# A change to a kernel

A Trainium2 kernel in raw Bass. Each change is traced through the code before it is run; then its result is given, and at the end why.

## The inputs

The reference program's inputs, by name, type and shape:

~~~text
x: float32 [8, 512, 256]
ctx_1024: float32 [8, 512, 256]
mask_BxS2_ff0: float32 [8, 512]
mask_Bx1xS_if1: int32 [8, 1, 512]
g_xattn: float32 [2]
g_ffn: float32 [2]
L0_xattn_Wq: float32 [256, 256]
L0_xattn_bq: float32 [256]
L0_xattn_Wk: float32 [256, 256]
L0_xattn_bk: float32 [256]
L0_xattn_Wv: float32 [256, 256]
L0_xattn_bv: float32 [256]
L0_xattn_Wp: float32 [256, 256]
L0_xattn_bp: float32 [256]
L0_ffn_gate_weight: float32 [32, 256]
L0_ffn_gate_up_proj: float32 [32, 384, 256]
L0_ffn_down_proj: float32 [32, 256, 192]
L1_xattn_Wq: float32 [256, 256]
L1_xattn_bq: float32 [256]
L1_xattn_Wk: float32 [256, 256]
L1_xattn_bk: float32 [256]
L1_xattn_Wv: float32 [256, 256]
L1_xattn_bv: float32 [256]
L1_xattn_Wo: float32 [256, 256]
L1_xattn_bo: float32 [256]
L1_ffn_wg: float32 [256, 8]
L1_ffn_w1: float32 [8, 256, 1024]
L1_ffn_b1: float32 [8, 1024]
L1_ffn_w2: float32 [8, 1024, 256]
L1_ffn_b2: float32 [8, 256]
~~~

## The kernel

This version passes the check below. Parts that the changes do not touch are left out, as marked.

~~~python
from contextlib import ExitStack
import concourse.bass as bass
from concourse import mybir
from concourse.alu_op_type import AluOpType as ALU
F32 = mybir.dt.float32
BF16 = mybir.dt.bfloat16
U32 = mybir.dt.uint32
I32 = mybir.dt.int32
ACT = mybir.ActivationFunctionType
AX = mybir.AxisListType
P = 128
B, S, D = 8, 512, 256
T = B * S
# ... lines 14 to 35 left out
def sb(c, ctx, name, shape, dt=F32):
    return ctx.enter_context(c.nc.sbuf_tensor(name, shape, dt))
class Semaphores:
# ... lines 39 to 45 left out
    def __exit__(self, *_):
# ... lines 47 to 50 left out
def wait(eng, sem, value):
    if isinstance(value, int) and value <= 0:
        return
    eng.wait_ge(sem, value)
# ... lines 55 to 58 left out
def pipeline(eng, n_items, prologue, iteration):
    prologue((0, 0))
    iteration((0, 0), (0, 1))
    with eng.Fori(1, n_items // 2) as it:
        iteration((it - 1, 1), (it, 0))
        iteration((it, 0), (it, 1))
    iteration((n_items // 2 - 1, 1), None)
def constants(c, g_xattn, g_ffn, table, rows1, x1, x3):
# ... lines 67 to 69 left out
    c.before = sb(c, ctx, "before", [P, P], BF16)
# ... lines 71 to 82 left out
    c.lanes = sb(c, ctx, "lanes", [P, P], BF16)
    c.tok1 = sb(c, ctx, "tok1", [P, 1])
# ... lines 85 to 89 left out
    with ExitStack() as tmp:
        ii = sb(c, tmp, "ii", [P, 1024], I32)
        empty = sb(c, tmp, "empty", [P, SPARE // P, W1])
        sem = lambda n: tmp.enter_context(nc.semaphore(n))
# ... lines 94 to 97 left out
        def _(sp):
# ... lines 99 to 104 left out
        def _(act):
# ... lines 106 to 108 left out
        def _(dve):
# ... lines 110 to 112 left out
            dve.tensor_copy(empty[:, :, D:D + 1], ii[:, 200:200 + SPARE // P].unsqueeze(2)).then_inc(empty_set, 1)
# ... lines 114 to 118 left out
            dve.tensor_copy(c.lanes[:, :], ii[:, 256:256 + P])
            dve.tensor_copy(c.tile_no[:, :], ii[:, 512:512 + NT * (SLOTS // P)])
            dve.tensor_copy(c.tok1[:, :], ii[:, 384:385])
# ... lines 122 to 128 left out
        def _(pool):
# ... lines 130 to 154 left out
                                   base=0, pattern=[[-1, P]], channel_multiplier=1)
            pool.affine_select(out=c.before[:, :], in_=c.before[:, :], compare_op=ALU.is_gt, fill=0.0,
                               base=0, pattern=[[1, P]], channel_multiplier=-1)
            pool.affine_select(out=c.hide_st[:, :], in_=c.hide_st[:, :], compare_op=ALU.is_ge, fill=HIDDEN,
                               base=0, pattern=[[1, P]], channel_multiplier=-1)
            pool.affine_select(out=c.hide_max[:, :], in_=c.hide_max[:, :], compare_op=ALU.is_ge, fill=HIDDEN,
                               base=0, pattern=[[-1, P]], channel_multiplier=1).then_inc(tables, 1)
            pool.wait_ge(tables, 2)
N_BANK = 2
N_MX, N_ST = 2, 3
# ... lines 165 to 171 stand in the diff
    36: ("shift", 1, 0, 0, 0), 39: ("o", 0, 1, 0, 0), 40: ("y", -1, 0, 0, 1), 41: ("y", -1, 1, 0, 0),
    43: ("v", 2, 1, 0, 1), 45: ("lg", -1, 0, 0, 0), 47: ("v", 2, 1, 1, 1), 51: ("q", 3, 0, 0, 1), 52: ("rank", -1, 0, 0, 0),
# ... lines 174 to 184 stand in the diff
    banks = {}
    for h in range(0, HEADS, 2):
        u = NT * h
        banks[u] = ((h, 0, 0), (h, 2, P))
        banks[u + 2] = ((h, 3, 0),)
        banks[u + 3] = ((h, 1, 0), (h + 1, 1, 2 * P))
        banks[u + 5] = ((h + 1, 0, 0), (h + 1, 2, P))
        banks[u + 7] = ((h + 1, 3, 0),)
    return banks
def score_banks(packed):
# ... lines 195 to 206 left out
def attention(c, layer, x_in, ctx_in, mask, wq, bq, wk, bk, wv, bv, wp, bp, wroute, x_out, rows,
# ... lines 208 to 210 left out
    E = E0 if layer == 0 else E1
# ... lines 212 to 221 left out
    HALF = HEADS // 2
# ... lines 223 to 233 left out
    with ExitStack() as ctx:
        t_ = lambda name, shape, dt=F32: sb(c, ctx, f"{name}_{layer}", shape, dt)
        phase_sems = ctx.enter_context(Semaphores(nc))
        sem = lambda n: phase_sems(f"{n}_{layer}")
# ... lines 238 to 256 left out
        on = t_("on", [P, NT, D])
# ... lines 258 to 265 left out
        N_ROW = 2 if layer else 1
        rowb = [t_(f"rowb{i}", [P, NT, W]) for i in range(N_ROW)]
        lgs, ex, rep = t_("lgs", [P, NT, E]), t_("ex", [P, NT, E]), t_("rep", [P, NT, E])
        lmx, rec = t_("lmx", [P, NT]), t_("rec", [P, NT])
        v8, k8 = t_("v8", [P, NT, 8]), t_("k8", [P, NT, 8])
        i8 = t_("i8", [P, NT, 8], U32)
        i8f = t_("i8f", [P, NT, 8])
        sel = t_("sel", [P, NSEL, NT, E], BF16)
        selsum = t_("selsum", [P, NT, E])
        pos, okay = t_("pos", [P, NSEL, NT, E]), t_("okay", [P, NSEL, NT, E])
        base = t_("base", [P, NSEL, E])
        idx = [t_(f"idx{i}", [P, NT, 8], U32) for i in range(2)]
        if layer == 0:
            lo_u, hi_u = t_("lo_u", [P, NT, 8], U32), t_("hi_u", [P, NT, 8], U32)
            lo_f, hi_f = t_("lo_f", [P, NT, 8]), t_("hi_f", [P, NT, 8])
            lo1 = [t_(f"lo1_{i}", [P, 8, P], BF16) for i in range(2)]
            hv = [t_(f"hv{i}", [P, 8, N_HI], BF16) for i in range(2)]
            listed, part_ = t_("listed", [P, NT, N_HI]), t_("part_", [P, NT, N_HI])
            found, missing = t_("found", [P, N_HI]), t_("missing", [P, N_HI])
        if layer:
            mask3 = t_("mask3", [P, B * S], BF16)
            maskc = t_("maskc", [P, B * NT])
        bank_ = lambda n: ctx.enter_context(nc.psum_tensor(f"{n}_{layer}", [P, 512], F32))
        work = [bank_(f"work{i}") for i in range(N_BANK)]
        mxb = [bank_(f"mxb{i}") for i in range(N_MX)]
        stb = [bank_(f"stb{i}") for i in range(N_ST)]
        ob = bank_("ob")
        with ExitStack() as tmp:
            w_in, b_in, stack_ones, w_t, w_put, w_ones, bv_rdy, bv_out, w_chain, b_chain, m_out, m_t, m_rdy, zeroed = (
                tmp.enter_context(nc.semaphore(f"{n}_{layer}")) for n in
                ("w_in", "b_in", "stack_ones", "w_t", "w_put", "w_ones", "bv_rdy", "bv_out", "w_chain", "b_chain", "m_out",
# ... lines 297 to 300 left out
            if layer == 0:
                route_nat = pt[0:E0, 0, 0:D]
                mrow = pt[0:B, 1, 0:S]
                mparts = parts[0:B, 0, 0:3, 0, :]
            else:
                nat = [pt[:, i, 0:NC * D].rearrange("p (c n) -> p c n", c=NC) for i in range(4)]
                mrow_i = kst[1][0:3, :, :].rearrange("p h s -> p (h s)").bitcast(I32)
                mcol_i = xT[0:B * NT, 0, 0:P].bitcast(I32)
                mcol = xT[0:B * NT, 1, 0:P]
# ... lines 310 to 313 left out
            def _(sp):
# ... lines 315 to 330 left out
                ones = m3T[0][0:3, :].unsqueeze(1).to_broadcast([3, HEADS, S])
# ... lines 332 to 341 left out
            def _(pe):
# ... lines 343 to 347 left out
                else:
                    for m, bank in enumerate((work[0], work[1], mxb[0], mxb[1])):
                        for co in range(NC):
                            for ci in range(NC):
                                last = pe.transpose(bank[:, ci * D + co * P:ci * D + (co + 1) * P],
# ... lines 353 to 355 left out
                    pe.transpose(stb[0][:, 0:B * NT], mcol, c.ident[0:B * NT, 0:B * NT]).then_inc(w_t, 1)
# ... lines 357 to 361 left out
            def _(dve):
# ... lines 363 to 374 left out
                dve.tensor_copy(bv3, bv_s[:, :].unsqueeze(2).to_broadcast([P, NC, 3])).then_inc(bv_rdy, 1)
                if layer == 0:
                    dve.tensor_scalar(mrow, mrow, 1.0 / SCALE, None, ALU.mult).then_inc(m_rdy, 1)
# ... lines 378 to 384 left out
                    dve.tensor_scalar(wp_s[:, :, :], wp_s[:, :, :], c.gates[:, 0:1], None, ALU.mult).then_inc(bv_rdy, 1)
                    dve.wait_ge(w_t, 1)
                    dve.tensor_copy(wr_s[:, :, :], work[0][:, 0:NC * E0].rearrange("p (c e) -> p c e", c=NC)).then_inc(w_put, 1)
                else:
                    dve.tensor_scalar(mcol, mcol_i, 0.0, None, ALU.not_equal).then_inc(m_t, 1)
                    dve.tensor_scalar(mask3[0:3, :], mrow_i, 0.0, None, ALU.not_equal).then_inc(m_t, 1)
                    for n, (s_, bank) in enumerate(((wq_s, work[0]), (wk_s, work[1]), (wv_s, mxb[0]))):
                        dve.wait_ge(w_t, n + 1)
                        dve.tensor_copy(s_[:, :, :], bank[:, :].rearrange("p (c n) -> p c n", c=NC))
                    dve.wait_ge(w_t, 4)
                    dve.tensor_scalar(wp_s[:, :, :], mxb[1][:, :].rearrange("p (c n) -> p c n", c=NC),
                                      c.gates[:, 1:2], None, ALU.mult).then_inc(bv_rdy, 1)
                    dve.wait_ge(w_t, 5)
                    dve.tensor_copy(maskc[:, :], stb[0][:, 0:B * NT]).then_inc(w_put, 1)
# ... lines 399 to 403 left out
                def three(dst, src):
# ... lines 405 to 408 left out
                    chain(dve.tensor_scalar(dst[0:3, :], b_h[0], c.ident[0:3, 0:1], None, ALU.mult))
                    for r in (1, 2):
                        chain(dve.scalar_tensor_tensor(out=dst[0:3, :], in0=b_h[r], scalar=c.ident[0:3, r:r + 1],
                                                       in1=dst[0:3, :], op0=ALU.mult, op1=ALU.add))
                if layer:
                    three(bq3, b_f[1])
                chain(dve.tensor_scalar(b_f[0], b_f[0], c.gates[0:3, layer:layer + 1], None, ALU.mult))
# ... lines 416 to 418 left out
        names = ("x_in", "c_in", "res_in", "parts_out", "x_out", "scat0", "scat1", "shift_in0", "shift_in1",
# ... lines 420 to 422 left out
                 "rchain", "lg_rdy", "ex_rdy", "sel_rdy", "idx_rdy", "mrdy", "gate_rdy", "row_out",
                 "hchain", "lo_rdy", "lchain")
        s = {n: sem(n) for n in names}
        full = {kind: sem(f"{kind}_full") for kind in PER_ITEM}
        evac = {kind: sem(f"{kind}_evac") for kind in PER_ITEM}
        stack_in = [[sem(f"stack_in{i}_{g}") for g in range(GROUPS)] for i in range(2)]
        N_STACK = 16 * (13 if causal else 12)
        block = ctx.enter_context(nc.Block())
        ITERATIONS = range(-3, B + 2)
        def item(it, k):
            return it + k if 0 <= it + k < B else None
        def bank_of(kind, t):
            return work[BANK[kind, t]]
        def rows_of(b):
            return slice(b * S, (b + 1) * S)
# ... lines 438 to 453 left out
        def _(sp):
# ... lines 455 to 457 left out
            def load_ctx(n):
                wait(sp, full["c"], 2 * n)
# ... lines 460 to 471 left out
            def stack(n, g):
# ... lines 473 to 479 left out
                if causal:
                    sp.dma_start(kst[par][ROW_MASK:ROW_MASK + 3, 4 * g:4 * g + 4, :],
                                 mask_dram[:, n:n + 1, :].to_broadcast([3, 4, S])).then_inc(stack_in[par][g], 16)
# ... lines 483 to 497 left out
            for it in ITERATIONS:
                prev, cur, nxt, nn, n3 = (item(it, k) for k in range(-1, 4))
                if nxt is not None:
                    stack(nxt, 3)
                if cur is not None:
                    shift(cur, 1)
                if nn is not None and nn + 1 < B:
                    load_ctx(nn + 1)
                if n3 is not None and n3 + 1 < B:
# ... lines 507 to 510 left out
                if prev is not None:
                    store(prev)
                if nn is not None:
                    stack(nn, 1)
                if prev is not None and cur is not None:
                    load_residual(cur)
                if nxt is not None:
                    shift(nxt, 0)
                if nn is not None:
                    stack(nn, 2)
                if layer == 0 and prev is not None:
                    store_rows(prev)
                if layer == 0 and cur is not None:
                    for dst in c.spares[cur::B]:
                        sp.dma_start(dst, c.blank[0:dst.shape[0], 0:dst.shape[1]]).then_inc(c.empty0, 16)
            sp.wait_ge(s["x_out"], 16 * B)
            if layer == 0:
                sp.wait_ge(s["row_out"], 16 * B)
                sp.wait_ge(c.empty0, 16 * len(c.spares))
        @block.tensor
        def _(pe):
            held = [None] * N_BANK
            def bank_free(kind, b, t):
                bank = BANK[kind, t]
                if held[bank]:
                    before, value = held[bank]
                    pe.wait_ge(evac[before], value)
                held[bank] = (kind, PER_ITEM[kind] * b + t + 1)
            def trip(kind, b, t, part):
                out = bank_of(kind, t)
                if part == 0:
                    bank_free(kind, b, t)
                if kind == "x" or kind == "c":
# ... lines 544 to 549 left out
                    for i in range(NT):
                        done = pe.transpose(out[:, i * P:(i + 1) * P], src[:, i, t * P:(t + 1) * P], c.ident[:, :])
                elif kind == "q":
                    if t == 0 and part == 0:
                        pe.wait_ge(evac["x"], 2 * b + 2)
                    done = pe.matmul(out[:, :], wq_s[:, part, t * P:(t + 1) * P], xT[:, part, :],
                                     start=part == 0, stop=part == 1 and not layer)
                    if layer and part == 1:
                        done = pe.matmul(out[:, :], bq3[:, t * P:(t + 1) * P], mask3[:, b * S:(b + 1) * S], start=False, stop=True)
                elif kind == "k":
                    if t == 0 and part == 0:
                        pe.wait_ge(evac["c"], 2 * b + 2)
                    done = pe.matmul(out[:, :], wk_s[:, part, t * P:(t + 1) * P], cT[:, part, :], start=part == 0, stop=part == 1)
                elif kind == "v":
                    tt = 2 * t + part
                    for ci in range(NC):
                        done = pe.matmul(out[:, part * D:(part + 1) * D], cT[:, ci, tt * P:(tt + 1) * P], wv_s[:, ci, :],
                                         start=ci == 0, stop=ci == NC - 1)
                elif kind == "o":
                    pe.wait_ge(s["ob_evac"], 4 * b + t + 1)
                    for i in range(NT):
                        done = pe.transpose(out[:, i * P:(i + 1) * P], oT[t % 2][:, i * P:(i + 1) * P], c.ident[:, :])
                elif kind == "n":
                    if t == 0:
                        pe.wait_ge(evac["o"], 4 * b + 4)
                    for i in range(NT):
                        done = pe.transpose(out[:, i * P:(i + 1) * P], on[:, i, t * P:(t + 1) * P], c.ident[:, :])
                elif kind == "p":
                    if t == 0 and part == 0:
                        pe.wait_ge(evac["n"], 2 * b + 2)
                    tt = 2 * t + part
                    for ci in range(NC):
                        pe.matmul(out[:, part * D:(part + 1) * D], onT[:, ci, tt * P:(tt + 1) * P], wp_s[:, ci, :],
                                  start=ci == 0, stop=False)
                    done = pe.matmul(out[:, part * D:(part + 1) * D], c.onesb[:, :], bp3[:, :], start=False, stop=True)
                elif kind == "y":
                    if t == 0:
                        pe.wait_ge(s["row_rdy"], b + 1)
                    for i in range(NT):
                        done = pe.transpose(out[:, i * P:(i + 1) * P], rowb[b % N_ROW][:, i, t * P:(t + 1) * P], c.ident[:, :])
                elif kind == "lg":
                    pe.wait_ge(evac["y"], 2 * b + 2)
                    for i in range(NT):
                        for ci in range(NC):
                            done = pe.matmul(out[:, i * E:(i + 1) * E], yT[:, ci, i * P:(i + 1) * P], wr_s[:, ci, :],
                                             start=ci == 0, stop=ci == NC - 1)
                elif kind == "rank":
                    pe.wait_ge(s["sel_rdy"], b + 1)
                    for k in range(NSEL):
                        for i in range(NT + 1):
                            o = (k * (NT + 1) + i) * E
                            if i < NT:
                                done = pe.matmul(out[:, o:o + E], c.before[:, :], sel[:, k, i, :], start=True, stop=i == 0)
                            for ii in range(i):
                                done = pe.matmul(out[:, o:o + E], c.onesb[:, :], sel[:, k, ii, :],
                                                 start=i == NT and ii == 0, stop=ii == i - 1)
                elif kind == "list":
                    pe.wait_ge(s["lo_rdy"], 4 * b + part + 1)
                    for k in range(8):
                        done = pe.matmul(out[:, N_HI * part:N_HI * (part + 1)], lo1[part % 2][:, k, :], hv[part % 2][:, k, :],
                                         start=k == 0, stop=k == 7)
                else:
                    pe.wait_ge(s["mrdy"], 2 * b + t + 1)
                    for qt in range(NT):
                        done = pe.matmul(out[0:3 * HALF, qt * P:(qt + 1) * P],
                                         m3[t][:, qt, :, :].rearrange("p r h -> p (r h)"), c.identb[:, :], start=True, stop=True)
                if part == 1 or kind not in TWO_PARTS:
                    done.then_inc(full[kind], 1)
            def maxima(n, u):
                par = n % 2
                rows_used = STACK + 3 if causal else STACK
                if u % 16 == 0:
                    pe.wait_ge(stack_in[par][u // 16], N_STACK * (n // 2 + 1))
                if u not in MAX_BANKS:
# ... lines 624 to 633 left out
            def scores(b, u):
# ... lines 635 to 641 left out
                bank = stb[no % N_ST]
                for h, kt, at in SCORE_BANKS[u]:
                    to = at if PACKED else q_from(kt)
                    last = pe.matmul(bank[:, to:to + S - q_from(kt)], kst[par][0:ROWS, h, kt * P:(kt + 1) * P],
                                     qst[par][0:ROWS, h, q_from(kt):S], start=True, stop=not causal)
                    if causal:
                        last = pe.matmul(bank[:, to:to + P], c.identb[:, :], c.hide_st[:, :], start=False, stop=True)
                last.then_inc(s["st_full"], 1)
            def values(b, g, call):
                at = sorted(VALUE_CALLS)[call]
                if g == 0 and call == 0:
                    pe.wait_ge(evac["v"], 2 * b + 2)
                scored = sum(u < 16 * (g + 1) and u // 16 == g and {kt for _, kt, _ in SCORE_BANKS[u]} <= USED[at] for u in SCORE_BANKS)
                pe.wait_ge(s["st_free"], N_SCORE * b + N_SCORE // GROUPS * g + scored)
                if call == 0:
                    wait(pe, s["ob_evac"], 4 * b + g)
                for kt in VALUE_CALLS[at]:
                    for j in range(4):
                        last = pe.matmul(ob[32 * j:32 * j + 32, q_from(kt):S], va[b % 3][:, kt, 4 * g + j, :],
                                         weights_of(b, g, kt, j), start=kt == 0, stop=kt == VALUE_CALLS[max(VALUE_CALLS)][-1],
# ... lines 662 to 668 stand in the diff
                    if nxt is not None:
                        maxima(nxt, u)
                    for call, at in enumerate(sorted(VALUE_CALLS)):
                        if u == at - 16 and prev is not None:
                            values(prev, GROUPS - 1, call)
                        if u >= at and (u - at) % 16 == 0 and cur is not None:
# ... lines 675 to 682 stand in the diff
                if u not in SCORE_BANKS:
                    return
                no = N_SCORE * b + SCORE_NO[u]
                if PACKED and u % 16 in (0, 7):
                    wait(act, s["pt_free"], N_CALL * b + u // 16 * 2 - (1 if u % 16 == 0 else 0))
                if not PACKED and u % 4 == 0:
                    last = quad(b, u) - PT_SLOTS // 4
                    wait(act, s["pt_free"], last // (4 // len(VALUE_CALLS)) + 1)
                act.wait_ge(s["st_full"], no + 1)
                q0 = 0 if PACKED else q_from(SCORE_BANKS[u][0][1])
                act.activation(pt[:, slot(b, u), q0:S], stb[no % N_ST][:, q0:S], ACT.Exp, scale=SCALE).then_inc(s["st_free"], 1)
            def outputs(b, g):
                act.wait_ge(s["pt_free"], N_CALL * b + len(VALUE_CALLS) * (g + 1))
                wait(act, full["o"], 4 * b + g - 1)
                act.activation(oT[g % 2][:, :], ob[:, :], ACT.Copy).then_inc(s["ob_evac"], 1)
            def evacuate(kind, b, t):
                src = bank_of(kind, t)
                act.wait_ge(full[kind], 2 * b + t + 1)
                if kind == "x":
                    wait(act, full["q"], 2 * b)
                    act.activation(xT[:, t, :], src[:, :], ACT.Copy).then_inc(evac["x"], 1)
                elif kind == "c":
                    wait(act, full["v"], 2 * b)
                    act.activation(cT[:, t, :], src[:, :], ACT.Copy).then_inc(evac["c"], 1)
                elif kind == "n":
                    wait(act, full["p"], 2 * b)
                    act.activation(onT[:, t, :], src[:, :], ACT.Copy).then_inc(evac["n"], 1)
                elif kind == "y":
                    wait(act, full["lg"], b)
                    act.activation(yT[:, t, :], src[:, :], ACT.Copy).then_inc(evac["y"], 1)
                elif kind == "v":
                    if t == 0 and b > 2:
                        act.wait_ge(s["pt_free"], N_CALL * (b - 2))
                    act.activation(va[b % 3][:, 2 * t:2 * t + 2, :, 0:DH],
                                   src[:, :].rearrange("p (t h d) -> p t h d", t=2, h=HEADS), ACT.Copy).then_inc(evac["v"], 1)
                else:
# ... lines 719 to 721 left out
                    if layer and side == 0:
                        hi = act.activation(parts[:, 0, 0, t, :], src[:, :], ACT.Copy)
                        done = act.activation(qk[:, 0, t, :], src[:, :], ACT.Copy)
                    else:
                        bias = (bq_s, bk_s)[side][:, t:t + 1]
                        hi = act.activation(parts[:, side, 0, t, :], src[:, :], ACT.Identity, bias=bias)
                        done = act.activation(qk[:, side, t, :], src[:, :], ACT.Identity, bias=bias)
                    if t == 1:
                        hi.then_inc(s["hi_" + kind], 1)
                    done.then_inc(evac[kind], 1)
            def norm1_apply(n, i):
                if i == 0:
                    act.wait_ge(s["rstd_rdy"], n + 1)
                    wait(act, full["x"], 2 * n)
                last = act.activation(xn[:, i, :], xin[:, i, :], ACT.Identity, bias=shift1[:, i:i + 1], scale=rstd[:, i:i + 1])
                if i == NT - 1:
                    last.then_inc(s["xn_rdy"], 1)
            def norm2_apply(b, i):
# ... lines 740 to 745 left out
                last = act.activation(rowb[b % N_ROW][:, i, 0:D], xres[:, i, :], ACT.Identity, bias=shift2[:, i:i + 1],
                                      scale=rstdb[:, i:i + 1])
                if i == NT - 1:
                    last.then_inc(s["row_rdy"], 1)
            def middle(n, side):
                act.wait_ge(s[("rest_q", "rest_k")[side]], n + 1)
                wait(act, s["parts_out"], 16 * n)
                for cc in range(NC):
                    last = act.activation(parts[:, side, 1, cc, :], qk[:, side, cc, :], ACT.Copy)
                last.then_inc(s[("mid_q", "mid_k")[side]], 1)
            def shift_out(n, hf):
# ... lines 757 to 776 stand in the diff
                        middle(nn, 1)
                    if u == 6 and cur is not None:
                        shift_out(cur, 1)
                    if u == 37 and nxt is not None:
                        shift_out(nxt, 0)
                    if u in (16, 17, 18, 20) and n3 is not None:
                        norm1_apply(n3, (16, 17, 18, 20).index(u))
                    if u in (33, 34, 35, 36) and prev is not None:
                        norm2_apply(prev, u - 33)
                    if u == 3 and prev is not None:
                        outputs(prev, 3)
                    if u in (19, 35, 51) and cur is not None:
                        outputs(cur, u // 16 - 1)
                    if u == 47 and prev is not None:
                        route(prev)
                    if u in TRIPS:
                        kind, k, t, part, _ = TRIPS[u]
                        ours = kind in ("x", "c", "n", "y") or kind in ("q", "k", "v") and part == 1
                        if ours and item(it, k) is not None:
                            evacuate(kind, item(it, k), t)
        @block.vector
        def _(dve):
# ... lines 799 to 802 left out
            def norm1_mean(n):
# ... lines 804 to 808 left out
                dve.tensor_scalar(minus1[:, :], mv[:, :, 0], -1.0, None, ALU.mult).then_inc(s["stat_rdy"], 1)
            def maxima(n, u):
# ... lines 811 to 813 left out
                (h, qt, _), *others = MAX_BANKS[u]
# ... lines 815 to 821 left out
            def shift_part(n, hf, r):
                heads = slice(HALF * hf, HALF * hf + HALF)
                link, at = s[f"mchain{hf}"], 4 * n + 2 * r
                if r == 0:
                    dve.wait_ge(s["max_free"], N_MAX * n + N_MAX // 2 * (hf + 1))
                    wait(dve, full["shift"], 2 * n + hf - 1)
# ... lines 828 to 836 left out
            def normalise(b, g):
                src = bank_of("o", g)[:, :].rearrange("p (t j c) -> p t j c", t=NT, j=4)
                dve.wait_ge(full["o"], 4 * b + g + 1)
                dve.reciprocal(rec4[:, :, :], src[:, :, :, DH]).then_inc(s["ochain"], 1)
                if g == 0:
                    wait(dve, full["n"], 2 * b)
                dve.wait_ge(s["ochain"], 4 * b + g + 1)
                dve.tensor_tensor(on[:, :, 4 * DH * g:4 * DH * (g + 1)].rearrange("p t (j d) -> p t j d", j=4), src[:, :, :, 0:DH],
                                  rec4[:, :, :].unsqueeze(3).to_broadcast([P, NT, 4, DH]), ALU.mult).then_inc(evac["o"], 1)
            def add_residual(b, t):
                dve.wait_ge(full["p"], 2 * b + t + 1)
# ... lines 848 to 854 left out
            def norm2_mean(b):
# ... lines 856 to 860 left out
                dve.tensor_scalar(minus2[:, :], mvb[:, :, 0], -1.0, None, ALU.mult).then_inc(s["stat2_rdy"], 1)
            bc = lambda ap: ap.unsqueeze(2).to_broadcast([P, NT, E])
            def route(b, link):
# ... lines 864 to 867 left out
                if link == 0:
                    dve.wait_ge(full["lg"], b + 1)
# ... lines 870 to 894 left out
                elif link == 5:
                    if layer == 0:
                        last = dve.tensor_scalar(selsum[:, :, :], rep[:, :, :], 0.0, None, ALU.is_lt)
                    else:
                        for k in range(2):
                            last = dve.tensor_tensor(sel[:, k, :, :], c.eid[:, :].unsqueeze(1).to_broadcast([P, NT, E]),
                                                     bc(i8f[:, :, k]), ALU.is_equal)
# ... lines 902 to 906 left out
                elif link == 7:
                    last = dve.tensor_tensor(ex[:, :, :], ex[:, :, :], selsum[:, :, :], ALU.mult)
                elif link == 8:
                    if layer:
                        dve.tensor_scalar(rowb[b % N_ROW][:, :, D:D + 1], c.tok0[:, :].unsqueeze(2), float(S * b), None, ALU.add)
                    dve.tensor_tensor(rowb[b % N_ROW][:, :, W - E:W], ex[:, :, :], bc(rec[:, :]), ALU.mult).then_inc(s["gate_rdy"], 1)
                    dve.sem_inc(s["rchain"], 1)
                    return
                elif link == 9:
                    dve.wait_ge(full["rank"], b + 1)
                    for k in range(NSEL):
                        last = dve.tensor_tensor(pos[:, k, :, :], got[:, k, 0:NT, :],
                                                 base[:, k, :].unsqueeze(1).to_broadcast([P, NT, E]), ALU.add)
# ... lines 920 to 922 left out
                elif link == 11:
                    for k in range(NSEL):
                        key = (c.key0[:, :] if layer == 0 else c.key1[:, k, :]).unsqueeze(1).to_broadcast([P, NT, E])
                        last = dve.tensor_tensor(pos[:, k, :, :], key, pos[:, k, :, :], ALU.subtract)
                elif link == 12:
                    last = dve.tensor_tensor(pos[:, :, :, :], pos[:, :, :, :], okay[:, :, :, :], ALU.mult)
                elif link == 13:
                    last = dve.tensor_tensor(pos[:, :, :, :], pos[:, :, :, :], sel[:, :, :, :], ALU.mult)
# ... lines 931 to 935 left out
                        for k in range(2):
                            last = dve.tensor_reduce(k8[:, :, k], pos[:, k, :, :], AX.X, ALU.max)
                elif link == 15 and layer:
                    wait(dve, s[f"scat{b % 2}"], 16 * NSCAT * (b // 2))
                    dve.tensor_scalar(idx[b % 2][:, :, 0:NK], k8[:, :, 0:NK], -1.0, NOWHERE, ALU.mult, ALU.add).then_inc(s["idx_rdy"], 1)
                    dve.sem_inc(s["rchain"], 1)
                    return
                elif link == 15:
                    last = dve.tensor_scalar(idx[0][:, :, :], k8[:, :, :], -1.0, NOWHERE, ALU.mult, ALU.add)
                elif link == 16:
# ... lines 946 to 951 stand in the diff
                    return
                last.then_inc(s["rchain"], 1)
            def one_hot(b, t, piece):
                if piece == 0:
                    dve.wait_ge(s["idx_rdy"], b + 1)
                    wait(dve, full["list"], 4 * b + t - 1)
                if piece < 2:
                    ks = slice(4 * piece, 4 * piece + 4)
                    dve.tensor_tensor(lo1[t % 2][:, ks, :], c.lanes[:, :].unsqueeze(1).to_broadcast([P, 4, P]),
                                      lo_f[:, t, ks].unsqueeze(2).to_broadcast([P, 4, P]), ALU.is_equal)
# ... lines 962 to 967 stand in the diff
                wait(dve, s["lchain"], b)
                if b:
                    dve.tensor_scalar(part_[:, :, :], got, 0.0, float(S * b), ALU.is_gt, ALU.mult)
                dve.tensor_tensor(listed[:, :, :], got, listed[:, :, :], ALU.add).then_inc(evac["list"], 1)
                dve.wait_ge(evac["list"], b + 1)
                if b:
                    dve.tensor_tensor(listed[:, :, :], listed[:, :, :], part_[:, :, :], ALU.add).then_inc(s["lchain"], 1)
                else:
                    dve.sem_inc(s["lchain"], 1)
            for it in ITERATIONS:
                done, prev, cur, nxt, nn, n3 = (item(it, k) for k in range(-2, 4))
                for u in range(STEPS):
# ... lines 980 to 988 stand in the diff
                    if u == 8 and prev is not None:
                        normalise(prev, 3)
                    if u in (9, 10, 11, 12) and n3 is not None:
                        norm1_stats(n3, u - 9)
                    if u == 13 and n3 is not None:
                        norm1_mean(n3)
                    if u in (17, 22) and prev is not None:
                        add_residual(prev, (17, 22).index(u))
                    if u in (23, 24, 26, 27) and prev is not None:
                        norm2_stats(prev, (23, 24, 26, 27).index(u))
                    if u == 28 and cur is not None:
                        normalise(cur, 0)
                    if u == 29 and prev is not None:
                        norm2_mean(prev)
                    if u in (32, 33, 34) and nxt is not None:
                        shift_part(nxt, 0, u - 32)
                    if u == 39 and cur is not None:
                        normalise(cur, 1)
                    if u in (45, 46) and prev is not None:
                        route(prev, u - 45)
                    if 48 <= u < 54 and prev is not None:
                        route(prev, u - 46)
                    if u == 53 and prev is not None:
                        route(prev, 8)
                    if u == 54 and prev is not None:
                        route(prev, 9)
                        route(prev, 10)
                    if u == 55 and cur is not None:
                        normalise(cur, 2)
                    if 56 <= u < 45 + N_LINK and prev is not None:
                        route(prev, u - 45)
            if token is not None:
                dve.wait_ge(s["lchain"], B)
                dve.scalar_tensor_tensor(out=part_[:, :, :], in0=listed[:, :, :], scalar=0.0, in1=c.tile_no[:, :].rearrange("p (t h) -> p t h", t=NT),
                                         op0=ALU.is_gt, op1=ALU.mult).then_inc(s["lchain"], 1)
                dve.wait_ge(s["lchain"], B + 1)
                dve.tensor_tensor(listed[:, :, :], listed[:, :, :], part_[:, :, :], ALU.add).then_inc(s["lchain"], 1)
                dve.wait_ge(s["lchain"], B + 2)
                dve.tensor_reduce(found[:, :], listed[:, :, :].rearrange("p t h -> p h t"), AX.X, ALU.add).then_inc(s["lchain"], 1)
                dve.wait_ge(s["lchain"], B + 3)
                dve.scalar_tensor_tensor(out=missing[:, :], in0=found[:, :], scalar=0.0, in1=c.spare1[:, :],
                                         op0=ALU.is_equal, op1=ALU.mult).then_inc(s["lchain"], 1)
                dve.wait_ge(s["lchain"], B + 4)
                dve.scalar_tensor_tensor(out=token[:, :], in0=found[:, :], scalar=-1.0, in1=missing[:, :],
                                         op0=ALU.add, op1=ALU.add).then_inc(s["lchain"], 1)
            if tot0 is not None:
                dve.wait_ge(evac["rank"], B)
                dve.tensor_copy(tot0[:, :], base[:, 0, :]).then_inc(s["ochain"], 1)
        @block.gpsimd
        def _(pool):
            def norm1(n):
# ... lines 1040 to 1046 left out
                if layer:
                    pool.tensor_tensor(rstd[:, :], rstd[:, :], maskc[:, n * NT:(n + 1) * NT], ALU.mult).then_inc(s["pchain"], 1)
                    pool.wait_ge(s["pchain"], at + 3)
                pool.tensor_tensor(shift1[:, :], minus1[:, :], rstd[:, :], ALU.mult).then_inc(s["rstd_rdy"], 1)
# ... lines 1051 to 1060 left out
                last.then_inc(s[("lo_q", "lo_k")[side]], 1)
            def norm2(b):
                pool.wait_ge(s["stat2_rdy"], b + 1)
                pool.tensor_scalar(rstdb[:, :], mvb[:, :, 1], EPS, None, ALU.add).then_inc(s["pchain2"], 1)
                pool.wait_ge(s["pchain2"], 2 * b + 1)
                pool.tensor_tensor(rstdb[:, :], rstdb[:, :], c.mhalf[:, :], ALU.pow).then_inc(s["pchain2"], 1)
                pool.wait_ge(s["pchain2"], 2 * b + 2)
                pool.tensor_tensor(shift2[:, :], minus2[:, :], rstdb[:, :], ALU.mult).then_inc(s["rstd2_rdy"], 1)
            def scatter(b, n0, n1):
                pool.wait_ge(s["idx_rdy"], b + 1)
                for n in range(n0, n1):
# ... lines 1072 to 1080 stand in the diff
                    if u == 5 and nn is not None:
                        low(nn, 0)
                    if u == 14 and n3 is not None:
                        norm1(n3)
                    if u == 16 and nn is not None:
                        rest(nn, 1)
                    if u == 22 and nn is not None:
                        low(nn, 1)
                    if u == 29 and prev is not None:
                        norm2(prev)
                    if u == 61 and n3 is not None:
                        rest(n3, 0)
            if layer:
                for par in range(2):
                    pool.wait_ge(s[f"scat{par}"], 16 * NSCAT * (B // 2))
def experts0(c, table, gate_up, down, x, token):
# ... lines 1097 to 1099 left out
    TILES = CAP0 // P
    N_ROW, AHEAD = 6, 4
    with ExitStack() as ctx:
        t_ = lambda name, shape, dt=F32: sb(c, ctx, f"e0_{name}", shape, dt)
# ... lines 1104 to 1120 left out
        bank = [ctx.enter_context(nc.psum_tensor(f"e0_bank{i}", [P, 512], F32)) for i in range(7)]
        x_b, gu_b, dn_b, g_b, u_b, y_b = bank[0], bank[1:3], bank[3], bank[4], bank[5], bank[6]
        block = ctx.enter_context(nc.Block())
        @block.sync
        def _(sp):
# ... lines 1126 to 1132 left out
        def _(pe):
# ... lines 1134 to 1183 left out
        def _(act):
            def evac(e):
                act.wait_ge(s["gu_full"], 2 * e + 1)
                wait(act, s["up_full"], 2 * (e - 1))
                act.activation(guT[e % 2][:, 0, :, :].rearrange("p q f -> p (q f)"), gu_b[0][:, 0:3 * P], ACT.Copy).then_inc(s["gu0_evac"], 1)
                act.wait_ge(s["dn_full"], e + 1)
                wait(act, s["y_full"], e - 2)
                act.activation(dnT[e % 3][:, 0, :], dn_b[:, 0:D], ACT.Copy)
                act.activation(dnT[e % 3][0:FR, 1, :], dn_b[0:FR, D:2 * D], ACT.Copy).then_inc(s["dn_evac"], 1)
# ... lines 1193 to 1200 left out
        def _(dve):
# ... lines 1202 to 1207 left out
            def hidden(e):
# ... lines 1209 to 1211 left out
                dve.tensor_tensor(h[e % 2][:, 0, :], u_b[:, 0:CAP0], sg[:, 0, :], ALU.mult)
                dve.tensor_tensor(h[e % 2][0:FR, 1, :], g_b[0:FR, CAP0:2 * CAP0], sg[0:FR, 1, :], ALU.mult).then_inc(s["h_done"], 1)
            def result(e):
                dve.wait_ge(s["y_full"], e + 1)
                wait(dve, added[(e - 3) % 2], 16 * TILES * ((e - 3) // 2 + 1))
                for i in range(TILES):
                    last = dve.tensor_scalar(y[e % 3][:, i, :], y_b[:, i * D:(i + 1) * D], row[e % N_ROW][:, i, D + e:D + e + 1],
                                             c.gates[:, 2:3], ALU.mult, ALU.mult)
# ... lines 1220 to 1231 left out
        def _(pool):
# ... lines 1233 to 1254 left out
def experts1(c, rows, w1, b1, w2, b2, x, tot0, out):
    nc = c.nc
    TILES, HC = CAP1 // P, F1 // P
    HALF = CAP1 // 2
    with ExitStack() as ctx:
        t_ = lambda name, shape, dt=F32: sb(c, ctx, f"e1_{name}", shape, dt)
# ... lines 1261 to 1283 left out
        def _(sp):
# ... lines 1285 to 1297 left out
            def iteration(cur, nxt):
                if nxt:
                    load(nxt)
# ... lines 1301 to 1305 left out
        def _(pe):
# ... lines 1307 to 1326 left out
            def down(b, blk, nxt=None):
# ... lines 1328 to 1330 left out
                for t in range(2):
                    trip = 2 * blk + t
                    wait(pe, s["y_evac"], at(4, b, trip - 1))
                    for i in range(2):
# ... lines 1335 to 1339 left out
                        if nxt:
                            turn(nxt, 2 * t + i)
# ... lines 1342 to 1345 left out
            def iteration(cur, nxt):
                up(cur, 1, 0, HC)
                down(cur, 0, nxt)
                if nxt:
                    up(nxt, 0, 0, HC)
# ... lines 1351 to 1353 left out
        def _(act):
            def evac(n, k):
                par, cc, hf = n[1], k // 2, k % 2
                act.wait_ge(s["x_full"], at(4, n, k + 1))
                act.activation(xT[par][:, cc, hf * HALF:(hf + 1) * HALF], xb[:, :], ACT.Copy).then_inc(s["x_evac"], 1)
            def hidden(b, blk, ks):
# ... lines 1360 to 1362 left out
                for k in ks:
# ... lines 1364 to 1370 left out
            def iteration(cur, nxt):
                hidden(cur, 1, (0, 2, 4, 6))
                if nxt:
                    for k in range(4):
                        evac(nxt, k)
                    hidden(nxt, 0, (0, 2, 4, 6))
            pipeline(act, E1, prologue, iteration)
        @block.vector
        def _(dve):
            full = tot0[:, :].unsqueeze(2).to_broadcast([P, E1, TILES])
            dve.tensor_tensor(late[:, :, :], c.slot_in[:, :, :], full, ALU.is_ge).then_inc(s["ichain"], 1)
            dve.tensor_scalar(gfl[:, :, :], full, -1.0, float(SLOTS), ALU.mult, ALU.add).then_inc(s["ichain"], 1)
            dve.wait_ge(s["ichain"], 2)
            dve.tensor_tensor(gfl[:, :, :], gfl[:, :, :], late[:, :, :], ALU.mult).then_inc(s["ichain"], 1)
# ... lines 1385 to 1387 left out
            def pick(n, first=False):
# ... lines 1389 to 1392 left out
                dve.tensor_copy(gidx_e[par][:, :].unsqueeze(1), gidx[:, bass.ds(e, 1), :]).then_inc(s["picked"], 1)
                if first:
                    dve.wait_ge(s["bias_in"], 32)
                dve.tensor_copy(b1_e[par][:, :].unsqueeze(1), b1_s[:, bass.ds(e, 1), :]).then_inc(s["small"], 1)
            def gates(n):
# ... lines 1398 to 1402 left out
                dve.tensor_scalar(wcol[par][:, :].unsqueeze(2), row[par][:, :, bass.ds(e + (D + 1), 1)],
                                  c.gates[:, 3:4], None, ALU.mult).then_inc(s["picked"], 1)
            def hidden(b, blk, ks):
# ... lines 1406 to 1408 left out
                for k in ks:
# ... lines 1410 to 1412 left out
            def result(b, blk):
# ... lines 1414 to 1417 left out
                for t in range(2):
                    trip = 2 * blk + t
                    dve.wait_ge(s["y_full"], at(4, b, trip + 1))
                    ys = y[par][:, 2 * trip:2 * trip + 2, :]
                    dve.tensor_tensor(ys, yb[t][:, :].rearrange("p (t d) -> p t d", t=2),
                                      b2_s[:, bass.ds(e, 1), :].to_broadcast([P, 2, D]), ALU.add).then_inc(s["y_evac"], 1)
                    dve.wait_ge(s["y_evac"], at(4, b, trip + 1))
                    for i in (2 * trip, 2 * trip + 1):
                        dve.tensor_scalar(y[par][:, i, :], y[par][:, i, :], wcol[par][:, i:i + 1], None, ALU.mult).then_inc(s["y_done"], 1)
# ... lines 1427 to 1430 left out
            def iteration(cur, nxt):
                if nxt:
                    pick(nxt)
                hidden(cur, 1, (1, 3, 5, 7))
                result(cur, 0)
                if nxt:
                    gates(nxt)
                    hidden(nxt, 0, (1, 3, 5, 7))
# ... lines 1439 to 1441 left out
        def _(pool):
# ... lines 1443 to 1457 left out
            def iteration(cur, nxt):
                if nxt:
                    gather(nxt)
# ... lines 1461 to 1463 left out
def program(nc, a, out):
    with ExitStack() as ctx:
# ... lines 1466 to 1472 left out
        mask_dram = dram("mask_parts", (3, B, S), BF16)
# ... lines 1474 to 1488 left out
def kernel(**inputs):
# ... lines 1490 to 1498 left out
    out = nc.dram_tensor("out_x", (B, S, D), F32, kind="ExternalOutput").ap()
# ... lines 1500 to 1502 left out
~~~

## The check

Each version is built for the chip and then run in the instruction-level simulator with its race detector on. The run must end, and the outputs must be finite and agree with the reference within bounds. A version can fail by a data race, a semaphore race, a deadlock, NaN or inf, wrong values, a read of memory that it has not written, or a refusal by the build. The simulator fills memory that was never written with NaN and refuses most reads of bytes that still belong to an earlier tile.

## Change 1, to the kernel above

~~~diff
--- before.py
+++ after.py
@@ -165,7 +165,6 @@
 TRIPS = {
     0: ("c", 2, 0, 0, 0), 1: ("c", 2, 1, 0, 1),
     3: ("k", 2, 0, 0, 0), 4: ("k", 2, 0, 1, 0), 5: ("shift", 0, 1, 0, 1),
-    18: ("list", -2, 0, 0, 0), 20: ("list", -2, 0, 1, 0), 25: ("list", -2, 0, 2, 0), 28: ("list", -2, 0, 3, 0),
     8: ("o", -1, 3, 0, 1), 9: ("k", 2, 1, 0, 0), 11: ("n", -1, 0, 0, 1), 12: ("k", 2, 1, 1, 0), 13: ("n", -1, 1, 0, 1),
     15: ("p", -1, 0, 0, 0), 16: ("p", -1, 0, 1, 0), 19: ("p", -1, 1, 0, 1), 21: ("p", -1, 1, 1, 1),
     24: ("x", 3, 0, 0, 1), 27: ("o", 0, 0, 0, 1), 31: ("x", 3, 1, 0, 0), 32: ("v", 2, 0, 0, 1), 35: ("v", 2, 0, 1, 1),
@@ -174,11 +173,11 @@
     53: ("q", 3, 0, 1, 1), 55: ("o", 0, 2, 0, 0), 56: ("q", 3, 1, 0, 1), 60: ("q", 3, 1, 1, 1)}
 PER_ITEM = {"x": 2, "q": 2, "c": 2, "k": 2, "v": 2, "o": 4, "n": 2, "p": 2, "y": 2, "lg": 1, "rank": 1, "shift": 2, "list": 1}
 TWO_PARTS = ("q", "k", "v", "p")
-BANK = {(kind, t): bank for kind, _, t, _, bank in TRIPS.values()}
+LIST_AT = {False: (37, 44, 50, 58), True: (18, 20, 25, 28)}
+BANK = {(kind, t): bank for kind, _, t, _, bank in TRIPS.values()} | {("list", 0): 0}
 STEPS = 64
 N_HI = SLOTS // P
-ONE_HOT_AT = (1, 4, 6, 9, 10, 12, 19, 20, 21, 23, 24, 25)
-TOKEN_AT = (7, 13, 22, 26)
+ONE_HOT_AT = (1, 4, 6, 7, 9, 10, 12, 14, 19, 20, 21, 22, 23, 24, 25, 26)
 def whole_banks():
     return {u: ((u // NT, u % NT, 0),) for u in range(STEPS)}
 def shared_banks():
@@ -662,7 +661,7 @@
                                          tile_position=(0, 32 * j))
                 last.then_inc(s["pt_free"], 1)
             for it in ITERATIONS:
-                prev, cur, nxt = (item(it, k) for k in range(-1, 2))
+                done, prev, cur, nxt = (item(it, k) for k in range(-2, 2))
                 for u in range(STEPS):
                     if cur is not None:
                         scores(cur, u)
@@ -675,8 +674,10 @@
                             values(cur, (u - at) // 16, call)
                     if u in TRIPS:
                         kind, k, t, part, _ = TRIPS[u]
-                        if item(it, k) is not None and (kind != "list" or layer == 0):
+                        if item(it, k) is not None:
                             trip(kind, item(it, k), t, part)
+                    if layer == 0 and done is not None and u in LIST_AT[done == B - 1]:
+                        trip("list", done, 0, LIST_AT[done == B - 1].index(u))
         @block.scalar
         def _(act):
             def exps(b, u):
@@ -757,20 +758,14 @@
                 act.wait_ge(full["shift"], 2 * n + hf + 1)
                 wait(act, s[f"shift_in{hf}"], 48 * n)
                 act.activation(m3T[hf][:, :], bank_of("shift", hf)[0:3 * HALF, :], ACT.Copy).then_inc(evac["shift"], 1)
-            def tokens(b, t):
-                act.wait_ge(s["hchain"], 4 * b + t + 1)
-                act.activation(hv[t % 2][:, :, :], hv[t % 2][:, :, :], ACT.Copy, scale=c.tok1[:, 0:1]).then_inc(s["lo_rdy"], 1)
             def route(b):
                 act.wait_ge(s["lg_rdy"], b + 1)
                 act.activation(ex[:, :, :], lgs[:, :, :], ACT.Exp).then_inc(s["ex_rdy"], 1)
             for it in ITERATIONS:
                 prev, cur, nxt, nn, n3 = (item(it, k) for k in range(-1, 4))
-                done = item(it, -2)
                 for u in range(STEPS):
                     if cur is not None:
                         exps(cur, u)
-                    if layer == 0 and done is not None and u in TOKEN_AT:
-                        tokens(done, TOKEN_AT.index(u))
                     if u == 3 and nn is not None:
                         middle(nn, 0)
                     if u == 21 and nn is not None:
@@ -946,6 +941,7 @@
                     dve.tensor_scalar(lo_u[:, :, :], idx[0][:, :, :], P - 1, None, ALU.bitwise_and)
                     last = dve.tensor_scalar(hi_u[:, :, :], idx[0][:, :, :], 7, None, ALU.logical_shift_right)
                 else:
+                    wait(dve, s["lo_rdy"], 4 * b)
                     dve.tensor_copy(lo_f[:, :, :], lo_u[:, :, :])
                     dve.tensor_copy(hi_f[:, :, :], hi_u[:, :, :]).then_inc(s["idx_rdy"], 1)
                     dve.sem_inc(s["rchain"], 1)
@@ -962,6 +958,9 @@
                 elif piece == 2:
                     dve.tensor_tensor(hv[t % 2][:, :, :], c.lanes[:, 0:N_HI].unsqueeze(1).to_broadcast([P, 8, N_HI]),
                                       hi_f[:, t, :].unsqueeze(2).to_broadcast([P, 8, N_HI]), ALU.is_equal).then_inc(s["hchain"], 1)
+                else:
+                    dve.wait_ge(s["hchain"], 4 * b + t + 1)
+                    dve.tensor_scalar(hv[t % 2][:, :, :], hv[t % 2][:, :, :], c.tok1[:, 0:1], None, ALU.mult).then_inc(s["lo_rdy"], 1)
             def enlist(b):
                 got = bank_of("list", 0)[:, 0:NT * N_HI].rearrange("p (t h) -> p t h", t=NT)
                 dve.wait_ge(full["list"], 4 * b + 4)
@@ -980,9 +979,9 @@
                     if nxt is not None and u in MAX_BANKS:
                         maxima(nxt, u)
                     if layer == 0 and done is not None:
-                        if u in ONE_HOT_AT:
-                            one_hot(done, ONE_HOT_AT.index(u) // 3, ONE_HOT_AT.index(u) % 3)
-                        if u == 29:
+                        if u in ONE_HOT_AT and done == B - 1:
+                            one_hot(done, ONE_HOT_AT.index(u) // 4, ONE_HOT_AT.index(u) % 4)
+                        if u == (59 if done < B - 1 else 29):
                             enlist(done)
                     if u < 3 and cur is not None:
                         shift_part(cur, 1, u)
@@ -1072,9 +1071,21 @@
                     i, k = n // NK, n % NK
                     pool.indirect_dma_start(rows, bass.IndirectOffsetOnAxis(idx[b % 2][:, i, k:k + 1], 0), rowb[b % N_ROW][:, i, :], None,
                                             bounds_check=2 * SLOTS - 1, oob_is_err=False).then_inc(s[f"scat{b % 2}"], 16)
+            def one_hot(b, t):
+                pool.wait_ge(s["idx_rdy"], b + 1)
+                wait(pool, full["list"], 4 * b + t - 1)
+                pool.tensor_tensor(hv[t % 2][:, :, :], c.lanes[:, 0:N_HI].unsqueeze(1).to_broadcast([P, 8, N_HI]),
+                                   hi_f[:, t, :].unsqueeze(2).to_broadcast([P, 8, N_HI]), ALU.is_equal).then_inc(s["hchain"], 1)
+                for ks in (slice(0, 4), slice(4, 8)):
+                    pool.tensor_tensor(lo1[t % 2][:, ks, :], c.lanes[:, :].unsqueeze(1).to_broadcast([P, 4, P]),
+                                       lo_f[:, t, ks].unsqueeze(2).to_broadcast([P, 4, P]), ALU.is_equal)
+                pool.wait_ge(s["hchain"], 4 * b + t + 1)
+                pool.tensor_scalar(hv[t % 2][:, :, :], hv[t % 2][:, :, :], c.tok1[:, 0:1], None, ALU.mult).then_inc(s["lo_rdy"], 1)
             for it in ITERATIONS:
                 done, prev, nn, n3 = item(it, -2), item(it, -1), item(it, 2), item(it, 3)
                 for u in range(STEPS):
+                    if layer == 0 and done is not None and done < B - 1 and u in (24, 31, 38, 45):
+                        one_hot(done, (24, 31, 38, 45).index(u))
                     if layer and done is not None and u in (0, 16, 18, 24):
                         quarter = (0, 16, 18, 24).index(u)
                         scatter(done, NSCAT // 4 * quarter, NSCAT // 4 * (quarter + 1))
~~~

### Trace

1. The hunks, in order.
- TRIPS loses its four "list" entries at u = 18, 20, 25, 28.
- `LIST_AT` gives list steps (37, 44, 50, 58) for non-final items and (18, 20, 25, 28) for the final one. `BANK` gains `("list", 0): 0`, PSUM bank `work[0]`. `ONE_HOT_AT` grows from 12 to 16 steps; `TOKEN_AT` goes.
- PE loop: `done` is added as item(it, -2).
- PE loop: after the TRIPS lookup, a `trip("list", done, 0, part)` is issued at the `LIST_AT` steps.
- ACT: `tokens` and its calls are removed (wait on `hchain`, in-place scale of `hv`, increment of `lo_rdy`).
- DVE route, last link: `wait(dve, s["lo_rdy"], 4 * b)` before `lo_f` and `hi_f` are rewritten.
- DVE `one_hot`: piece 3 scales `hv` by `c.tok1`.
- DVE loop: `one_hot` only for item B-1; `enlist` at u = 59 for others, u = 29 for the last.
- Pool: a new `one_hot` writes `hv` and `lo1` at u = 24, 31, 38, 45 for done < B-1.

2. Names and counts. `ONE_HOT_AT` has 16 entries: 1,4,6,7 / 9,10,12,14 / 19,20,21,22 / 23,24,25,26, which is four pieces for each of four t. `BANK` read with ("list", 0) resolves to 0. `PER_ITEM["list"]` is still 1, so `held` for a list of item b becomes ("list", b + 1), matched by one `evac["list"]` increment per `enlist`. "list" is not in `TWO_PARTS`, so each of its four trips increments `full["list"]`, giving 4b + 4 per item.

3. Are the Pool operands legal? `hv`, `lo1`, `lo_f`, `hi_f`, `c.lanes` and `c.tok1` are all made by `sb`, so all are SBUF. The Trainium skill's PSUM page bars GpSimd from PSUM only; nothing here is in PSUM. `is_equal` and a multiply by a [P, 1] scalar are elementwise. No refusal follows from the printed lines.

4. Pool ordering for item 0. `pool.wait_ge(s["idx_rdy"], 1)` is met by DVE's `hi_f` copy in route(0) during it = 1. At t = 0 the wait is on -1 and is skipped. `hv[0]` is written with `hchain` -> 1, the two halves of `lo1[0]` are written, then `wait_ge(hchain, 1)` precedes the scale of `hv[0]`, which increments `lo_rdy` -> 1. Can a core's share be behind when another core reads it? Each operand uses the same partitions as its output, so no Q7 core reads what another Q7 core wrote. Does `lo_rdy` cover `lo1`? The skill's GPSIMD description has each core take its instructions in strict FIFO order, and completion requires all eight, so the last instruction's increment stands behind both `lo1` writes.

5. Reuse of `hv` and `lo1`. t = 2 waits `full["list"]` >= 4b + 1, meaning the t = 0 matmuls that read slot 0 have finished. t = 3 waits 4b + 2. For b = 1, t = 0 waits 3, covering item 0's t = 2. The double buffer is guarded.

6. `lo_f` reuse: route(1) at it = 2 overwrites `lo_f` after `lo_rdy` >= 4, which needs all four Pool pieces of item 0. Pool piece 3 needs `full["list"]` >= 2, i.e. PE's list trips at u = 37 and u = 44. So DVE progress now depends on PE passing u = 44 in it = 2. That dependency is fine only if PE does pass it.

7. What does PE do with bank 0 between u = 37 and u = 58? In the version before, the list trips ran at 18, 20, 25, 28, between p (15, 16) and x at 31 (bank 0); trips inside that window, 19, 21, 24 and 27, have bank 1. In the new window the TRIPS with bank 0 are u = 39 ("o", t = 1), 41 ("y", 1), 45 ("lg"), 52 ("rank") and 55 ("o", 2).

8. The first such iteration is it = 2: done = 0, prev = 1, cur = 2, nxt = 3. `LIST_AT[False]` applies, as 0 is not 7.
- u = 36: `trip("shift", 3, 0, 0)` takes bank 0 and leaves held[0] = ("shift", 2*3 + 0 + 1) = ("shift", 7).
- u = 37: `trip("list", 0, 0, 0)`. Part is 0, so `bank_free` emits `wait_ge(evac["shift"], 7)`. ACT does `shift_out(3, 0)` at its u = 37, needing only `full["shift"]` 7 and the `shift_in0` wait; these do not depend on later list trips. Then held[0] = ("list", 1). PE waits `lo_rdy` >= 1, met by step 4, runs eight matmuls and `full["list"]` becomes 1.
- u = 39: TRIPS has `39: ("o", 0, 1, 0, 0)`; item(2, 0) = 2 exists. Part is 0, so `bank_free("o", 2, 1)` sees held[0] = ("list", 1) and emits `pe.wait_ge(evac["list"], 1)`.

9. Who increments `evac["list"]`? Only `enlist`, on its `dve.tensor_tensor(listed...)`. `enlist(0)` begins with `dve.wait_ge(full["list"], 4 * b + 4)`, that is 4. `full["list"]` is 1 when PE reaches u = 39. The other three increments come from the PE list trips at u = 44, 50 and 58, which stand behind the blocked wait in PE's own stream.

10. Could something let PE past? The queue's look-ahead only pulls LDWEIGHTS forward; the skill states that matmuls start and complete in program order, and a wait holds the stream. Could `evac["list"]` already be 1? No `enlist` runs before it = 2 (done is None for it < 2), and item 0 is the first. Could `held` avoid the entry? `held[bank] = (kind, ...)` is set whenever part == 0, and the list trip at part 0 calls it with bank 0. The cycle is closed: PE at u = 39 waits for DVE `enlist(0)`, which waits for PE at u = 58.

11. Had the wait been absent, o would have written all 512 columns of bank 0 over the partial list, so the bank choice conflicts with the window either way; the printed wait turns it into a stop.

12. The remaining places, briefly. The last item keeps its old window (18, 20, 25, 28) with bank 0 free, so it would not stop there. Its DVE `one_hot` waits `full["list"]` >= 27 at t = 0, which puts DVE's `hchain` and `lo_rdy` increments after all of Pool's, so no competing increments appear. Removing ACT `tokens` removes its `hchain` wait, which Pool and DVE piece 3 now each carry. No race in the printed code precedes it = 2, u = 39: `lo_f` is not rewritten before `lo_rdy` 4, and the bank 0 list write at u = 37 follows the shift evacuation.

13. Weighing. The new Pool work is ordered by its semaphores. The certain fault is the list accumulation held open in `work[0]` across u = 39, met for item 0 in layer 0 on every schedule. The forecast is a deadlock: PE waits on `evac["list"]` >= 1 while DVE's `enlist(0)` needs `full["list"]` >= 4.

Verdict before the run: it deadlocks (chance of passing: 3 in 100).

### Result

The version was refused by the build.

~~~text
AssertionError: tensor_tensor on nc.gpsimd: is_equal with in0 dt.bfloat16, in1 dt.float32 and out dt.bfloat16 has no Pool-engine datapath: with a floating-point out the Pool engine runs only pow, or add, subtract and mult on floating-point inputs (neuron-cc: NCC_IBIR766 "the Pool engine only supports pow/add/subtract/mult for float TensorTensor", or NCC_IXCG966 / NCC_IXCG083 when in0 is a 32- or 64-bit integer); use nc.vector.tensor_tensor
  line 1489, in program: attention(c, 0, flat(a["x"]), flat(a["ctx_1024"]), a["mask_BxS2_ff0"],
  line 1036, in attention: @block.gpsimd
  line 1088, in _: one_hot(done, (24, 31, 38, 45).index(u))
  line 1077, in one_hot: pool.tensor_tensor(hv[t % 2][:, :, :], c.lanes[:, 0:N_HI].unsqueeze(1).to_broadcast([P, 8, N_HI]),
~~~

## Trying a fix

The build refuses `is_equal` in `pool.tensor_tensor` at line 1077: inputs bf16 and fp32, output bf16. With a floating output this Pool form allows only pow, add, subtract and mult. Change 1 brought in this compare and repeated it in both `lo1` halves; step 3 wrongly took it for legal. Exact small integers differ by zero only where equal, so a subtract followed by `tensor_scalar` against 0.0 can keep the work on Pool, with one `hchain` wait between. Steps 8 to 10 name a second fault behind the refusal: the list holds bank 0 from u = 37 past u = 39, 41, 45, 52 and 55. Its hole is u = 17 to 30, so trips return to 18, 20, 25, 28, `enlist` to 29, and Pool steps move ahead to 2, 9, 19, 23.

~~~diff
--- before.py
+++ after.py
@@ -174,5 +174,5 @@
 PER_ITEM = {"x": 2, "q": 2, "c": 2, "k": 2, "v": 2, "o": 4, "n": 2, "p": 2, "y": 2, "lg": 1, "rank": 1, "shift": 2, "list": 1}
 TWO_PARTS = ("q", "k", "v", "p")
-LIST_AT = {False: (37, 44, 50, 58), True: (18, 20, 25, 28)}
+LIST_AT = {False: (18, 20, 25, 28), True: (18, 20, 25, 28)}
 BANK = {(kind, t): bank for kind, _, t, _, bank in TRIPS.values()} | {("list", 0): 0}
 STEPS = 64
@@ -982,5 +982,5 @@
                         if u in ONE_HOT_AT and done == B - 1:
                             one_hot(done, ONE_HOT_AT.index(u) // 4, ONE_HOT_AT.index(u) % 4)
-                        if u == (59 if done < B - 1 else 29):
+                        if u == 29:
                             enlist(done)
                     if u < 3 and cur is not None:
@@ -1076,15 +1076,17 @@
                 wait(pool, full["list"], 4 * b + t - 1)
                 pool.tensor_tensor(hv[t % 2][:, :, :], c.lanes[:, 0:N_HI].unsqueeze(1).to_broadcast([P, 8, N_HI]),
-                                   hi_f[:, t, :].unsqueeze(2).to_broadcast([P, 8, N_HI]), ALU.is_equal).then_inc(s["hchain"], 1)
+                                   hi_f[:, t, :].unsqueeze(2).to_broadcast([P, 8, N_HI]), ALU.subtract)
                 for ks in (slice(0, 4), slice(4, 8)):
-                    pool.tensor_tensor(lo1[t % 2][:, ks, :], c.lanes[:, :].unsqueeze(1).to_broadcast([P, 4, P]),
-                                       lo_f[:, t, ks].unsqueeze(2).to_broadcast([P, 4, P]), ALU.is_equal)
+                    last = pool.tensor_tensor(lo1[t % 2][:, ks, :], c.lanes[:, :].unsqueeze(1).to_broadcast([P, 4, P]),
+                                              lo_f[:, t, ks].unsqueeze(2).to_broadcast([P, 4, P]), ALU.subtract)
+                last.then_inc(s["hchain"], 1)
                 pool.wait_ge(s["hchain"], 4 * b + t + 1)
-                pool.tensor_scalar(hv[t % 2][:, :, :], hv[t % 2][:, :, :], c.tok1[:, 0:1], None, ALU.mult).then_inc(s["lo_rdy"], 1)
+                pool.tensor_scalar(lo1[t % 2][:, :, :], lo1[t % 2][:, :, :], 0.0, None, ALU.is_equal)
+                pool.tensor_scalar(hv[t % 2][:, :, :], hv[t % 2][:, :, :], 0.0, c.tok1[:, 0:1], ALU.is_equal, ALU.mult).then_inc(s["lo_rdy"], 1)
             for it in ITERATIONS:
                 done, prev, nn, n3 = item(it, -2), item(it, -1), item(it, 2), item(it, 3)
                 for u in range(STEPS):
-                    if layer == 0 and done is not None and done < B - 1 and u in (24, 31, 38, 45):
-                        one_hot(done, (24, 31, 38, 45).index(u))
+                    if layer == 0 and done is not None and done < B - 1 and u in (2, 9, 19, 23):
+                        one_hot(done, (2, 9, 19, 23).index(u))
                     if layer and done is not None and u in (0, 16, 18, 24):
                         quarter = (0, 16, 18, 24).index(u)
~~~

Subtract is on the permitted list, and the old list window ends before bank 0 is wanted at u = 31. Each Pool piece precedes the PE trip that reads it, and the pieces for t = 2 and 3 follow the trips that free their slots. Counts of `hchain` and `lo_rdy` stay at four per item. The main risk is that the build also refuses the Pool compare in `tensor_scalar`, or its mix of an immediate and a pointer scalar. Chance of passing: 70 in 100.

The patched version passed the check.

The run confirms that Pool takes subtract in this form and an `is_equal` `tensor_scalar`, with 0.0 beside `c.tok1` as scalars; the patched version was not run on a chip. The patch cures the refusal and keeps the one-hots of all items but the last on Pool. It gives up the change's later list window, 37 to 58, and `enlist` at 59, leaving both entries of `LIST_AT` alike. No run tested either half alone.

## Why change 1 failed

The deciding rule comes from the build's message, and it binds the operation and the dtypes together, wherever the operands lie. `c.lanes` and `hv` are declared `BF16`, and `hi_f` takes the `F32` default of `t_`. The kernel before the change made the same comparisons with `dve.tensor_tensor`, on the Vector engine, where that Pool rule does not apply.

The second fault was not run alone. Its rule is that a PSUM bank claimed in PE's own stream must be given back before the next claim there can pass. Here the release, `evac["list"]`, needs all four list trips, so no other trip may claim `work[0]` between the first and the last of them in PE's stream. Before the change the trips at 18, 20, 25 and 28 kept to that.

On a chip. The build refuses this version, so no program exists and nothing reaches a chip.

The trace in hindsight. Step 3 went wrong. It said "`is_equal` and a multiply by a [P, 1] scalar are elementwise. No refusal follows from the printed lines". It tested only the memory of the operands and assumed that Pool runs every elementwise operation as a TensorTensor. The printed `ALU.is_equal` and the declarations gave the operation and all three dtypes that needed a check.

Steps 8 to 10 hold on a recount, though not run: a build refusal comes before any deadlock, so the forecast in step 13 named the wrong failure. In the patched version the list trips meet only bank 1 trips inside their window, at 19, 21, 24 and 27, and the bank 0 trip at 31 waits for `enlist`, which needs only trips that PE has already issued.

Step 12 gave a weak reason. `full["list"]` >= 27 leaves item 6's t = 3 open; the order comes from `wait(dve, s["lo_rdy"], 4 * b)`, 28 for item 7, ahead of its `idx_rdy`.

To carry over. When a change moves a `tensor_tensor` from the Vector engine to Pool, check the ALU operation together with the input and output dtypes, not only that the operands lie in SBUF: the build refused `is_equal` with a floating-point output there, while it accepted a subtract followed by a `tensor_scalar` comparison with 0.0.
